# A change to a kernel

A Trainium2 kernel in raw Bass. Each change is traced through the code before it is run; then its result is given, and at the end why.

## The inputs

From the reference program:

~~~python
kernel_name = 'mk_sandwich_d1_jaxref_r8_52352d'
_drawn_inputs = setup_inputs
def setup_inputs(seed: int=0):
    np.random.seed(seed)
    _w = jnp.asarray
    def _L0_attn_setup():
        import jax, jax.numpy as jnp
        import numpy as np
        import math
        B, T, E = (2, 256, 256)
        G, QPG, D = (4, 4, 128)
        def sinusoidal_pe(t, d, dtype):
            pos = jnp.arange(t, dtype=jnp.float32)[:, None]
            i = jnp.arange(0, d, 2, dtype=jnp.float32)
            inv_freq = jnp.exp(-(jnp.log(10000.0) * i / d))
            ang = pos * inv_freq
            pe = jnp.zeros((t, d), dtype=jnp.float32)
            pe = pe.at[:, 0::2].set(jnp.sin(ang)).at[:, 1::2].set(jnp.cos(ang))
            return pe.astype(dtype)
        key = jax.random.key(seed)
        ks = jax.random.split(key, 6)
        s = lambda fan_in: 1.0 / math.sqrt(fan_in)
        return {'x': jax.random.normal(ks[0], (B, T, E), dtype=jnp.float32), 'wq': jax.random.uniform(ks[1], (E, G * QPG * D), jnp.float32, -s(E), s(E)), 'bq': jax.random.uniform(ks[2], (G * QPG * D,), jnp.float32, -s(E), s(E)), 'wkv': jax.random.uniform(ks[3], (E, 2 * G * D), jnp.float32, -s(E), s(E)), 'bkv': jax.random.uniform(ks[4], (2 * G * D,), jnp.float32, -s(E), s(E)), 'wo': jax.random.uniform(ks[5], (G * QPG * D, E), jnp.float32, -s(G * QPG * D), s(G * QPG * D))}
    _L0_attn_in = _L0_attn_setup()
    def _L0_ffn_setup():
        import jax, jax.numpy as jnp
        import numpy as np
        H = 256
        F = 176
        E = 64
        TOP_K = 6
        CAP = 64
        SCALE = 1.0
        F_SH = 2 * F
        B, S = (1, 256)
        key = jax.random.key(seed)
        ks = jax.random.split(key, 8)
        s = 0.02
        return {'hidden_states': jax.random.normal(ks[0], (B, S, H), jnp.float32), 'gate_w': jax.random.normal(ks[1], (E, H), jnp.float32) * s, 'w_gate': jax.random.normal(ks[2], (E, H, F), jnp.float32) * s, 'w_up': jax.random.normal(ks[3], (E, H, F), jnp.float32) * s, 'w_down': jax.random.normal(ks[4], (E, F, H), jnp.float32) * s, 'sh_gate': jax.random.normal(ks[5], (F_SH, H), jnp.float32) * s, 'sh_up': jax.random.normal(ks[6], (F_SH, H), jnp.float32) * s, 'sh_down': jax.random.normal(ks[7], (H, F_SH), jnp.float32) * s}
    _L0_ffn_in = _L0_ffn_setup()
    _d = {'L0_attn_x': _L0_attn_in['x'], 'L0_attn_wq': _L0_attn_in['wq'], 'L0_attn_bq': _L0_attn_in['bq'], 'L0_attn_wkv': _L0_attn_in['wkv'], 'L0_attn_bkv': _L0_attn_in['bkv'], 'L0_attn_wo': _L0_attn_in['wo'], 'L0_ffn_gate_w': _L0_ffn_in['gate_w'], 'L0_ffn_w_gate': _L0_ffn_in['w_gate'], 'L0_ffn_w_up': _L0_ffn_in['w_up'], 'L0_ffn_w_down': _L0_ffn_in['w_down'], 'L0_ffn_sh_gate': _L0_ffn_in['sh_gate'], 'L0_ffn_sh_up': _L0_ffn_in['sh_up'], 'L0_ffn_sh_down': _L0_ffn_in['sh_down']}
    _x0 = _d['L0_attn_x']
    _d['L0_attn_x'] = jax.random.normal(jax.random.fold_in(jax.random.key(seed), 1), (8, 512, 256), dtype=_x0.dtype)
    del _x0
    return _d
def setup_inputs(seed=0):
    import zlib
    import numpy as np
    out = dict(_drawn_inputs(seed))
    spreads = {}
    factors = {'L0_attn_bq': 2.822,
     'L0_ffn_gate_w': 3.506,
     'L0_ffn_w_gate': 2.861,
     'L0_ffn_w_up': 2.748,
     'L0_ffn_w_down': 2.758}
    for name, (base, spread) in spreads.items():
        noise = np.random.default_rng([zlib.crc32(name.encode()), seed]).standard_normal(out[name].shape)
        drawn = base * np.exp(spread * noise) if base else spread * noise
        out[name] = jnp.asarray(drawn.astype(out[name].dtype))
    for name, factor in factors.items():
        out[name] = (out[name] * factor).astype(out[name].dtype)
    return out
~~~

## The kernel

This version passes the check below. Parts that the changes do not touch are left out, as marked.

~~~python
from contextlib import ExitStack
import concourse.bass as bass
from concourse import mybir
F32 = mybir.dt.float32
F32R = mybir.dt.float32r
BF16 = mybir.dt.bfloat16
I32 = mybir.dt.int32
U32 = mybir.dt.uint32
ALU = mybir.AluOpType
ACT = mybir.ActivationFunctionType
AX = mybir.AxisListType.X
P = 128
TOP_K = 6
CAP = 64
# ... lines 15 to 17 left out
class Chan:
    def __init__(self, bank, full, taken):
        self.bank, self.full, self.taken = bank, full, taken
def build(nc, x, wq, bqT, wkv, bkvT, wo, gwT, w_in, w_out, sgT, suT, sdT, consts, out):
    NB, T, E = x.shape
# ... lines 23 to 27 left out
    NE, F = 2 * w_in.shape[0], w_in.shape[4] // 2
# ... lines 29 to 36 left out
    TRASH = 2 * CAP
# ... lines 38 to 40 left out
    NP = NE // 2
# ... lines 42 to 45 left out
    firsts_dram = nc.dram_tensor("first_tokens", [1, NE // 2 * CAP], F32, kind="Internal").ap()
# ... lines 47 to 55 left out
    with ExitStack() as ctx:
        def sem(name):
            return ctx.enter_context(nc.semaphore(name))
        at = [0]
        base = nc.sbuf_usable_end - nc.sbuf_bytes_remaining
        at[0] = (base + 31) // 32 * 32
        def place(name, shape, dt):
            size = 4 if dt in (F32, F32R, I32, U32) else 2
            for n in shape[1:]:
                size *= n
            t = nc.alloc_sbuf_tensor_at(name, shape, dt, offset=at[0])
            at[0] += (size + 31) // 32 * 32
            return t
        weights_at = at[0]
        wq_h, wq_l = (place(f"wq_{s}", [P, EC, NQ * P], F32R) for s in "hl")
        wkv_h, wkv_l = (place(f"wkv_{s}", [P, EC, 2 * NG * P], F32R) for s in "hl")
        wkv_end = at[0]
        wo_h, wo_l = (place(f"wo_{s}", [P, NQ, E], F32R) for s in "hl")
        weights_end = at[0]
        sg_h, sg_l = (place(f"sg_{s}", [P, EC, FS], F32R) for s in "hl")
        su_h, su_l = (place(f"su_{s}", [P, EC, FS], F32R) for s in "hl")
        sd_h, sd_l = (place(f"sd_{s}", [P, NF, E], F32R) for s in "hl")
# ... lines 78 to 85 left out
        work_at = at[0]
        xn_h, xn_l = (place(f"xn_{s}", [P, EC, T], F32R) for s in "hl")
        k_both = place("k_both", [P, 2, NG, T], F32R)
        k_h, k_l = (k_both[:, s] for s in range(2))
        v_h, v_l = (place(f"v_{s}", [P, TT, NG * P], F32R) for s in "hl")
        heads_at = at[0]
        q_sum = place("q_sum", [P, T], F32)
        q_h, q_l = (place(f"q_{s}", [P, 2, T], F32R) for s in "hl")
# ... lines 94 to 96 left out
        pt_h, pt_l = (place(f"pt_{s}", [P, tri[TT]], F32R) for s in "hl")
# ... lines 98 to 100 left out
        heads_end = at[0]
        xio = place("xio", [P, TT, E], F32)
        stage_at = at[0]
        o_h, o_l = (place(f"o_{s}", [P, T], F32R) for s in "hl")
        ytr_at = at[0]
        ytr = place("ytr", [P, EC, T], F32)
        rows = place("rows", [P, TT, ROW], F32)
        x2_h, x2_l = (place(f"x2_{s}", [P, EC, HT], F32R) for s in "hl")
        sig = place("sig", [P, HT], F32)
        gated = place("act", [P, HT], F32)
        a_h, a_l = (place(f"a_{s}", [P, NF, HT], F32R) for s in "hl")
        stage_end = at[0]
        at[0] = ytr_at
        x2c_h, x2c_l = (place(f"x2c_{s}", [P, EC, HT], F32R) for s in "hl")
        at[0] = stage_end
# ... lines 116 to 121 left out
        keys = place("keys", [P, CAP + T], F32)
        first = place("first", [P, CAP], F32)
# ... lines 124 to 127 left out
        zero_f = keys[:, CAP:CAP + ROW]
# ... lines 129 to 132 left out
        end_at = at[0]
        assert end_at <= nc.sbuf_usable_end, (end_at, nc.sbuf_usable_end)
        at[0] = stage_at
        STG = 2048
        stage = [place(f"stage{i}", [P, STG], F32) for i in range(3)]
        assert at[0] <= stage_end
        at[0] = weights_at
        NW, NWA = 12, 8
        w_gu, w_dn, w_where = [], [], []
        for s in range(NW):
            if s == NWA:
                assert at[0] <= weights_end
                at[0] = work_at
            w_gu.append(place(f"w_gu{s}", [P, 2, EC, 2 * F], F32))
            w_dn.append(place(f"w_dn{s}", [P, 2, 2, E], F32))
            w_where.append(at[0])
        atr = [place(f"atr{i}", [P, 2, P], F32) for i in range(2)]
        assert at[0] <= heads_at
        at[0] = w_where[NWA - 1]
        firsts = [place("firsts0", [P, NP // 2, CAP], F32)]
        assert at[0] <= weights_end
        at[0] = heads_end
        firsts.append(place("firsts1", [P, NP // 2, CAP], F32))
        assert at[0] <= stage_at
        at[0] = stage_at
        NX, ND = 8, 4
        dsum = [place(f"dsum{i}", [P, E], F32) for i in range(ND)]
        at[0] = stage_at
        gate_s, up_s = ([place(f"{n}{k}", [P, HT], F32) for k in range(2)] for n in ("gate_s", "up_s"))
        at[0] = heads_at
        sig_p, act_p = ([place(f"{n}{k}", [P, HT], F32) for k in range(2)] for n in ("sig_p", "act_p"))
        at[0] = heads_at
        xg = [place(f"xg{i}", [P, ROW], F32) for i in range(NX)]
        xt = [place(f"xt{i}", [P, EC, P], F32) for i in range(2)]
        ex = [place(f"ex{i}", [P, F], F32) for i in range(2)]
        half_w = [place(f"half_w{i}", [P, 1], F32) for i in range(2)]
        ag = [place(f"ag{i}", [P, F], F32) for i in range(2)]
        tok2 = place("tok2", [P, 2 * CAP], F32)
# ... lines 171 to 181 stand in the diff
        gated_b = place("act_b", [P, HT], F32)
        assert at[0] <= heads_end, (at[0], heads_end)
        at[0] = heads_at
        fa = [place(f"fa{b}", [P, TT, E], F32) for b in range(NB)]
        fstat = [place(f"fstat{i}", [P, TT, 6], F32) for i in range(2)]
        fmv = [place(f"fmv{i}", [P, TT, 2], F32) for i in range(2)]
        fnw = [place(f"fnw{b}", [P, 2, TT], F32) for b in range(NB)]
        assert at[0] <= end_at, (at[0], end_at)
        at[0] = weights_at
        fb = [place(f"fb{b}", [P, TT, E], F32) for b in range(NB)]
        assert at[0] <= weights_end
        at[0] = work_at
        fx = [place(f"fx{b}", [P, TT, E], F32) for b in range(NB)]
        assert at[0] <= heads_at
        RING = ("s0", "t0", "s1", "t1", "f")
        bank = {n: ctx.enter_context(nc.psum_tensor(f"bank_{n}", [P, 512], F32))
                for n in ("s0", "s1", "t0", "t1", "o", "y0", "y1", "f")}
        lanes = [(a_h, a_l, sig, gated), (ab_h, ab_l, sig_b, gated_b)]
        def plain(ap):
            return ap.bitcast(F32)
        dma_const, dma_zero, dma_x = sem("dma_const"), sem("dma_zero"), sem("dma_x")
        dma_stage = [sem(f"dma_stage{i}") for i in range(3)]
        dma_x2, dma_rows, dma_x2in = sem("dma_x2"), sem("dma_rows"), sem("dma_x2in")
        dma_ffn = [sem(f"dma_ffn{k}") for k in range(2)]
        dma_firsts, dma_firsts_in = sem("dma_firsts"), sem("dma_firsts_in")
        dma_w = [sem(f"dma_w{s}") for s in range(NW)]
        dma_g = [sem(f"dma_g{i}") for i in range(NX)]
        dma_s, dma_out = [sem(f"dma_s{i}") for i in range(2)], sem("dma_out")
        dma_f = [sem(f"dma_f{b}") for b in range(NB)]
        zero_made = sem("zero_made")
        consts_made = sem("consts_made")
        split_high, split_low, rest_low = sem("split_high"), sem("split_low"), sem("rest_low")
        rest_made = sem("rest_made")
        exp_made, row_inv, prob_made = (sem(n) for n in ("exp_made", "row_inv", "prob_made"))
        pt_high, values_in = (sem(n) for n in ("pt_high", "values_in"))
        o_high, o_low, out_in, y0_out, y1_out = (
            sem(n) for n in ("o_high", "o_low", "out_in", "y0_out", "y1_out"))
        pos_high, pos_low = sem("pos_high"), sem("pos_low")
        xn_high, v_high, x2_high = sem("xn_high"), sem("v_high"), sem("x2_high")
        var_made, inv_made = sem("var_made"), sem("inv_made")
        x_normed, y_normed, x2_made, x2_normed = (
            sem(n) for n in ("x_normed", "y_normed", "x2_made", "x2_normed"))
        top_made, mask_made, router_exp, weights_made = (
            sem(n) for n in ("top_made", "mask_made", "router_exp", "weights_made"))
        tanh_raw = sem("tanh_raw")
        tanh_made, gate_made, a_high, a_low = ([sem(f"{n}{k}") for k in range(2)]
                                               for n in ("tanh_made", "gate_made", "a_high", "a_low"))
        shift_made = sem("shift_made")
        tok_made, gates_out, gates_made = (sem(n) for n in ("tok_made", "gates_out", "gates_made"))
        slots_made, slots_turned, index_made = sem("slots_made"), sem("slots_turned"), sem("index_made")
# ... lines 232 to 239 stand in the diff
        ring = [Chan(bank[n], sem(f"{n}_full"), sem(f"{n}_taken")) for n in RING]
        BESIDE = {
            (0, 1): ("v", 0, 0), (1, 0): ("v", 0, 1), (3, 1): ("k", 1), (4, 2): ("v", 1, 0), (5, 2): ("x2t", 0),
            (6, 1): ("rt", 0), (6, 2): ("v", 1, 1), (7, 1): ("k", 2), (7, 2): ("mt", 0), (8, 0): ("gu", 0, 0),
            (8, 1): ("gu", 0, 1), (8, 2): ("gu", 0, 2), (9, 0): ("sd", 0), (9, 1): ("x2t", 1), (9, 2): ("rt", 1),
            (10, 0): ("mt", 1), (10, 1): ("gu", 1, 0), (10, 2): ("gu", 1, 1), (11, 0): ("k", 3),
            (11, 2): ("gu", 1, 2), (13, 1): ("sd", 1), (14, 0): ("tx", 0), (14, 1): ("tx", 1), (15, 0): ("k", 0)}
        QUIET = {
            (2, 3): ("stat1",), (3, 3): ("norm1",), (4, 1): ("stat2",), (5, 1): ("norm2",), (11, 0): ("statx",),
            (13, 1): ("normx",)}
        LATER = [(name, NB - 2, (k,)) for name in ("gu", "sd") for k in range(2)]
        TOKENS = ("x2t", "rt", "mt", "gu", "sd", "stat1", "norm1", "stat2", "norm2")
        AHEAD = ("tx", "statx", "normx")
        RING_ORDER = (("b", 3, 1), ("t", 0, 2), ("s", 3, 0), ("t", 3, 1), ("b", 0, 0), ("b", 1, 0), ("s", 2, 0),
                      ("t", 2, 1), ("s", 1, 0), ("t", 1, 1), ("s", 0, 0), ("b", 2, 0))
        V_ORDER, V_LATE = (3, 2, 1, 0), (2, 3)
        def due(steps, n, ph):
            b, h = divmod(n, NQ)
            if ph == 3 and steps is BESIDE:
                return ("q", n + 2) if n + 2 < N else None
            step = steps.get((h, ph))
            if step is None or n >= N:
                return None
            if step[0] in TOKENS:
                b -= 1
                if (step[0], b, step[1:2]) in LATER:
                    return None
            elif step[0] in AHEAD or step == ("k", 0):
                b += 1
            return (step[0], b, *step[1:]) if 0 <= b < NB else None
        def o_parts(n):
            return [slice(0, T)] if n < N - 1 else [slice(0, HT), slice(HT, T)]
# ... lines 272 to 275 left out
        def picks(n):
# ... lines 277 to 279 left out
            return (b, r) if 0 <= b < LAST and r < CAP // 8 else None
# ... lines 281 to 303 left out
        def use(*step):
            u, place_ = divmod(USE[step], len(ring))
            c = ring[place_]
            return c.bank, c.full, c.taken, u
# ... lines 308 to 341 left out
        def wq_parts(k):
            for c in range(EC):
                cols = slice(k * n, (k + 1) * n)
# ... lines 345 to 382 left out
        def sync_program(sp):
# ... lines 384 to 449 left out
            def load_pair(j):
# ... lines 451 to 454 left out
                for rows_ in (slice(0, SPREAD), slice(SPREAD, F2)):
# ... lines 456 to 474 left out
            sp.dma_start(firsts_dram.rearrange("o (j c) -> (o j) c", c=CAP), tok2[0:NE:2, 0:CAP]
# ... lines 476 to 478 left out
            n = NP // 2 * CAP
            for k in range(2):
                sp.dma_start(firsts[k][CAP:2 * CAP, :, :].rearrange("p j c -> p (j c)"),
                             firsts_dram[:, k * n:(k + 1) * n].to_broadcast([CAP, n])).then_inc(dma_firsts_in, 16)
            store_ffn(LAST, 1)
            store_ffn(LAST, 0)
            for j in range(NW, NP):
                load_pair(j)
            sp.wait_ge(dma_x2, 16 * NB)
            for b in range(NB):
                sp.wait_ge(down_in, NP // NW * NW + 1 + b * 5 // 8)
# ... lines 490 to 492 left out
            def store_out(b, parts=1):
                for k in range(parts):
                    q = slice(TT // parts * k, TT // parts * (k + 1))
# ... lines 496 to 498 left out
            for copy in range(2):
                sp.wait_ge(dma_s[copy], 16 * (NP // 2))
# ... lines 501 to 509 left out
        def tensor_program(pe):
            def mm(o, l, r, start=False, stop=False):
                return pe.matmul(o, l, r, start=start, stop=stop, skip_group_check=True)
            def mm3(o, l, r, start):
                mm(o, l[0], r[0], start=start)
                mm(o, l[0], r[1])
                return mm(o, l[1], r[0], stop=True)
# ... lines 517 to 563 left out
            def scores(n, i):
# ... lines 565 to 573 left out
                if i == 0:
                    mm(bk[:, 0:2 * P].rearrange("p (s k) -> p s k", s=2), q_h[:, r, 0:P], k_both[:, :, g, 0:P], start=True)
                    mm(bk[:, 0:P], q_l[:, r, 0:P], k_h[:, g, 0:P], stop=True).then_inc(full, 1)
# ... lines 577 to 589 left out
            def values(n, j):
# ... lines 591 to 601 left out
                mm3(bank["o"][:, j * P:T], [v[:, j, g * P:(g + 1) * P] for v in (v_h, v_l)],
                    [q[:, inv[j]:inv[j + 1]] for q in (pt_h, pt_l)], start=j == V_ORDER[0]).then_inc(values_in, 1)
            def project_out(n):
# ... lines 605 to 609 left out
                for i in range(TT):
# ... lines 611 to 613 left out
                    last = mm3(bank[f"y{i // 2}"][:, i % 2 * E:(i % 2 + 1) * E],
# ... lines 615 to 626 left out
            def route(b, k):
# ... lines 628 to 634 left out
                for i in range(2):
                    o_ = bk[:, 2 * i * NE:2 * (i + 1) * NE]
                    for c in range(EC):
                        xh, xl = (a[:, c, i * P:(i + 1) * P] for a in (x2h, x2l))
                        mm(o_, xh, gw[:, c, :, :].rearrange("p s n -> p (s n)"), start=c == 0)
                        last = mm(o_[:, 0:NE], xl, gw[:, c, 0, :], stop=c == EC - 1)
# ... lines 641 to 739 left out
            pe.transpose(bank["o"][:, 0:NE], tok2[0:NE, :], ident[0:NE, 0:NE])
            pe.transpose(bank["o"][:, NE:2 * NE], sct2[0:NE, :], ident[0:NE, 0:NE])
            pe.transpose(bank["o"][:, 2 * NE:3 * NE], aside2[0:NE, :], ident[0:NE, 0:NE]).then_inc(slots_turned, 1)
            shared_down(LAST, 0)
            def expert_turn(j):
                bk = bank[f"y{j % 2}"]
# ... lines 746 to 748 left out
                src = xg[j % NX][:, 0:E].rearrange("p (m c) -> p m c", c=EC)
                for c in range(EC):
                    last = pe.transpose(bk[:, c * P:(c + 1) * P], src[:, :, c], ident[:])
                last.then_inc(x_turned, 1)
            def expert_in(j):
                r, bk = j % 2, bank[f"s{j % 2}"]
                if j > 1:
                    pe.wait_ge(act_made, j - 1)
                pe.wait_ge(xt_made, j + 1)
                pe.wait_ge(dma_w[j % NW], 48 * (j // NW + 1))
                for u in range(2):
                    for c in range(EC):
                        last = mm(bk[u * CAP:(u + 1) * CAP, 0:2 * F], xt[r][:, c, u * CAP:(u + 1) * CAP],
                                  w_gu[j % NW][:, u, c, :], start=c == 0, stop=c == EC - 1)
                last.then_inc(gate_in, 1)
            def activations_turn(j):
                r, bk = j % 2, bank["of"[j % 2]]
                if j > 1:
                    pe.wait_ge(atr_made, j - 1)
                pe.wait_ge(act_made, j + 1)
                src = ag[r][:].rearrange("p (m c) -> p m c", c=2)
                for c in range(2):
                    last = pe.transpose(bk[0:F2, c * P:(c + 1) * P], src[:, :, c], ident[:])
                last.then_inc(act_turned, 1)
            def expert_out(j):
                r, bk = j % 2, bank[f"t{j % 2}"]
                if j > 1:
                    pe.wait_ge(d_made, j - 1)
                pe.wait_ge(atr_made, j + 1)
                for u in range(2):
                    for c in range(2):
                        last = mm(bk[u * CAP:(u + 1) * CAP, 0:E], atr[r][0:F2, c, u * CAP:(u + 1) * CAP],
                                  w_dn[j % NW][0:F2, u, c, :], start=c == 0, stop=c == 1)
# ... lines 782 to 790 stand in the diff
            for j in range(NP):
                if j + 1 < NP:
                    expert_in(j + 1)
                activations_turn(j)
                if j + 2 < NP:
                    expert_turn(j + 2)
                if j:
                    add_second(j - 1)
                expert_out(j)
            add_second(NP - 1)
        def scalar_program(act):
            def split(n):
                piece, src, hi, _, scale = parts[n]
                act.wait_ge(dma_stage[pieces[piece][0]], piece_in(piece))
                act.activation(hi, src, ACT.Copy, scale=scale).then_inc(split_high, 1)
            def xn_split(b, c):
                bk, full, _, u = use("tx", b, c)
                act.wait_ge(full, u + 1)
                act.activation(xn_h[:, c, :], bk[:], ACT.Copy).then_inc(xn_high, 1)
            def position(h_, step):
                _, _, taken, u = use(*step)
                act.wait_ge(taken, u + 1)
                act.activation(h_, sum_of(step), ACT.Copy).then_inc(pos_high, 1)
            def make_q(n):
                position(q_h[:, n % 2, :], ("q", n))
            def make_k(b, g):
                position(k_h[:, g, :], ("k", b, g))
            def make_v(b, half, s2):
                bk, full, _, u = use("v", b, half, s2)
                ng = NG // 2
                act.wait_ge(full, u + 1)
                act.activation(v_h[:, 2 * s2:2 * s2 + 2, half * ng * P:(half + 1) * ng * P],
                               bk[:].rearrange("p (s n) -> p s n", s=2), ACT.Copy).then_inc(v_high, 1)
# ... lines 824 to 830 left out
            def turned_high(n, j):
# ... lines 832 to 835 left out
                act.activation(pt_h[:, inv[j]:inv[j + 1]], bk[:, 0:(TT - j) * P], ACT.Copy
                               ).then_inc(pt_high, 1)
            def output_high(n):
                g = n % NQ // QPG
                act.wait_ge(values_in, 4 * n + 4)
                act.activation(o_h[:], bank["o"][:], ACT.Identity, bias=bkv_s[:, 2 * g + 1:2 * g + 2]
                               ).then_inc(o_high, 1)
            def y_out(b):
# ... lines 844 to 849 left out
                act.activation(rows[:, 0:2, 0:E], bank["y0"][:].rearrange("p (i e) -> p i e", i=2), ACT.Copy
                               ).then_inc(y0_out, 1)
            def turn_x2(b, k):
# ... lines 853 to 856 left out
                act.activation(x2_of(b, k)[0][:], bk[:].rearrange("p (c t) -> p c t", c=EC), ACT.Copy
# ... lines 858 to 871 left out
            def gate_high(b, k, n):
# ... lines 873 to 875 left out
                act.activation(lanes[lane][0][0:fn, n, :], lanes[lane][3][0:fn, :], ACT.Copy
# ... lines 877 to 880 left out
            def shared_down(b, k):
# ... lines 882 to 885 left out
                act.activation(ytr[:, k, :].rearrange("p (i e) -> p i e", i=2),
                               bk[:].rearrange("p (i e) -> p i e", i=2), ACT.Copy).then_inc(taken, 1)
# ... lines 888 to 938 left out
            def gate_out(step):
# ... lines 940 to 945 left out
                act.activation(gate_s[r][0:fn, :], bk[0:fn, 0:HT], ACT.Copy)
                act.activation(up_s[r][0:fn, :], bk[0:fn, HT:2 * HT], ACT.Copy, scale=0.5).then_inc(taken, 1)
                act.wait_ge(tanh_raw, step + 1)
                act.activation(s_, s_, ACT.Copy, bias=1.0).then_inc(gates_out, 1)
# ... lines 950 to 955 left out
            def gate_in_high(step):
# ... lines 957 to 960 left out
                act.activation(lanes[lane][0][0:fn, n, :], made[0:fn, :], ACT.Copy).then_inc(a_high[lane], 1)
# ... lines 962 to 978 left out
            for i in range(TT):
                last = act.activation(xio[:, i, :], xio[:, i, :], ACT.Identity, bias=shift[:, i:i + 1])
            last.then_inc(x2_made, 1)
            shared_down(L1, 1)
            gate_out(4)
            gate_in_high(3)
            gate_out(5)
            gate_in_high(4)
            shared_down(L1, 0)
            gate_out(6)
            gate_in_high(5)
            gate_out(7)
            gate_in_high(6)
            gate_out(8)
            gate_in_high(7)
            last_tanh()
            gate_in_high(8)
            shared_down(LAST, 1)
            gate_in_high(9)
            shared_down(LAST, 0)
            def expert_turn(j):
                act.wait_ge(x_turned, j + 1)
                act.activation(xt[j % 2][:, :, :].rearrange("p c n -> p (c n)"), bank[f"y{j % 2}"][:, 0:EC * P],
                               ACT.Copy).then_inc(xt_made, 1)
            def expert_act(j):
                act.wait_ge(gate_in, j + 1)
                act.activation(ex[j % 2][:], bank[f"s{j % 2}"][:, 0:F], ACT.Tanh, scale=0.5).then_inc(gate_tanh, 1)
            def activations_turn(j):
                act.wait_ge(act_turned, j + 1)
                act.activation(atr[j % 2][0:F2, :, :].rearrange("p c n -> p (c n)"), bank["of"[j % 2]][0:F2, 0:2 * P],
                               ACT.Copy).then_inc(atr_made, 1)
            def expert_out(j):
# ... lines 1011 to 1018 stand in the diff
            expert_turn(0)
            expert_turn(1)
            expert_act(0)
            for j in range(NP):
                if j + 1 < NP:
                    expert_act(j + 1)
                activations_turn(j)
                if j + 2 < NP:
                    expert_turn(j + 2)
                if j:
                    first_out(j - 1)
                expert_out(j)
            first_out(NP - 1)
            for b in range(NB):
                act.wait_ge(bias_made, b + 1)
                for k in range(TT if b < LAST else TT // 2):
                    act.activation(fa[b][:, k, :], fa[b][:, k, :], ACT.Identity, scale=fnw[b][:, 0, k:k + 1],
                                   bias=fnw[b][:, 1, k:k + 1]).then_inc(final_normed, 1)
        def vector_program(dve):
            steps = [0]
            def done(instruction):
                steps[0] += 1
                instruction.then_inc(vec_step, 1)
                dve.wait_ge(vec_step, steps[0])
            def split(n):
                _, src, hi, lo, scale = parts[n]
                dve.wait_ge(split_high, n + 1)
                dve.scalar_tensor_tensor(out=lo, in0=src, scalar=scale, in1=plain(hi), op0=ALU.mult, op1=ALU.subtract
                                         ).then_inc(split_low, 1)
            def variance(sources, statt, mvt, nwt):
                n = len(sources)
                for i, s_ in enumerate(sources):
                    last = dve.bn_stats(statt[:, i, :], s_)
                done(last)
# ... lines 1053 to 1062 left out
            def normed(o, s_, i):
                return dve.tensor_scalar(o, s_, mv[:, i, 0:1], nw[:, 0, i:i + 1], ALU.subtract, ALU.mult)
# ... lines 1065 to 1089 left out
            def xn_split(b, c):
                bk, _, taken, _ = use("tx", b, c)
                dve.wait_ge(xn_high, 2 * b + c + 1)
                dve.tensor_tensor(xn_l[:, c, :], bk[:], plain(xn_h[:, c, :]), ALU.subtract).then_inc(taken, 1)
# ... lines 1094 to 1105 left out
            def make_v(b, half, s2):
# ... lines 1107 to 1110 left out
                dve.tensor_tensor(l_, bk[:].rearrange("p (s n) -> p s n", s=2), plain(h_), ALU.subtract
# ... lines 1112 to 1133 left out
            def turned_low(n, j):
# ... lines 1135 to 1137 left out
                dve.tensor_tensor(l_, bk[:, 0:(TT - j) * P], plain(h_), ALU.subtract).then_inc(taken, 1)
            def output_low(n):
                g = n % NQ // QPG
                for cols in o_parts(n):
                    dve.wait_ge(o_high, n + 1)
                    dve.scalar_tensor_tensor(out=o_l[:, cols], in0=bank["o"][:, cols],
                                             scalar=bkv_s[:, 2 * g + 1:2 * g + 2], in1=plain(o_h[:, cols]),
                                             op0=ALU.add, op1=ALU.subtract).then_inc(o_low, 1)
            def y_out(b):
# ... lines 1147 to 1151 left out
                dve.tensor_copy(rows[:, 2:4, 0:E], bank["y1"][:].rearrange("p (i e) -> p i e", i=2)).then_inc(y1_out, 1)
            def turn_x2(b, k):
# ... lines 1154 to 1158 left out
                dve.tensor_tensor(x2l[:], bk[:].rearrange("p (c t) -> p c t", c=EC), plain(x2h[:]), ALU.subtract
                                  ).then_inc(taken, 1)
            def route(b, k):
                bk, full, taken, u = use("rt", b, k)
                k2 = slice(2 * k, 2 * k + 2)
# ... lines 1164 to 1168 left out
                done(dve.tensor_copy(left[:, :, 0:NE], halves[:, :, 1, :]))
# ... lines 1170 to 1173 left out
                done(last)
# ... lines 1175 to 1178 left out
                done(last)
                dve.tensor_scalar(mask[:, k2, :], left[:, :, 0:NE], -BIG, None, ALU.is_equal).then_inc(mask_made, 1)
            def turn_mask(b, k):
                bk, full, taken, u = use("mt", b, k)
                k2 = slice(2 * k, 2 * k + 2)
# ... lines 1184 to 1186 left out
                dve.scalar_tensor_tensor(out=keys[0:NE, CAP + k * HT:CAP + (k + 1) * HT], in0=key_row[0:NE, :],
# ... lines 1188 to 1190 left out
                done(dve.reciprocal(pinv[:, k2], psum_[:, k2]))
# ... lines 1192 to 1195 left out
            def pick(b, r):
# ... lines 1197 to 1201 left out
                done(dve.max(o_, span))
                if r < CAP // 8 - 1:
                    done(dve.match_replace(span, o_, span, 0.0))
                else:
                    done(dve.tensor_copy(keys[0:NE, 0:CAP], first[0:NE, :]))
            def gate_silu(b, k, n):
# ... lines 1208 to 1211 left out
                done(dve.scalar_tensor_tensor(out=s_, in0=s_, scalar=1.0, in1=bk[0:fn, 0:HT], op0=ALU.add,
# ... lines 1213 to 1239 left out
            dve.memset(keys[0:NE, 0:CAP], 0.0)
# ... lines 1241 to 1305 left out
            def y_block(i):
                return bank[f"y{i // 2}"][:, i % 2 * E:(i % 2 + 1) * E]
            def variance_half(blocks, k, statt, mvt):
                for i in half(k):
                    last = dve.bn_stats(statt[:, i, :], blocks(i))
                done(last)
# ... lines 1312 to 1314 left out
            def add_y(k):
# ... lines 1316 to 1319 left out
                done(last)
            def norm_half(k):
                dve.wait_ge(inv_made, VARS.index(("x2", LAST, k)) + 1)
                for i in half(k):
                    last = dve.tensor_scalar(rows[:, i, 0:E], xio[:, i, :], mv2[:, i, 0:1], nw2[:, 0, i:i + 1],
                                             ALU.subtract, ALU.mult)
# ... lines 1326 to 1345 left out
            for r in range(CAP // 8):
                pick(LAST, r)
            key = keys[0:NE, 0:CAP]
            slot = key_row[0:NE, 0:2 * CAP]
            for u in range(2):
                at_ = slice(u * CAP, (u + 1) * CAP)
                tok = dve.tensor_scalar(tok2[0:NE, at_], key, -1.0, float(NT), ALU.mult, ALU.add)
                if not u:
                    tok.then_inc(tok_made, 1)
                last = dve.scalar_tensor_tensor(out=aside2[0:NE, at_], in0=key, scalar=0.0, in1=slot[:, at_],
                                                op0=ALU.is_equal, op1=ALU.mult)
            done(last)
            done(dve.scalar_tensor_tensor(out=sct2[0:NE, :], in0=tok2[0:NE, :], scalar=copy_at[0:NE, 0:1],
                                          in1=aside2[0:NE, :], op0=ALU.add, op1=ALU.subtract))
            dve.scalar_tensor_tensor(out=aside2[0:NE, :], in0=sct2[0:NE, :], scalar=copy_at[0:NE, 1:2],
                                     in1=slot, op0=ALU.subtract, op1=ALU.add).then_inc(slots_made, 1)
            b, k, n = GATES[-1]
            bk, _, _, _ = use("gu", b, k, n)
            lane, fn = lane_of(b, k), FCH[n][1]
            high, low, s_, made = (t[0:fn] for t in lanes[lane])
            dve.wait_ge(gates_out, len(GATES))
            done(dve.scalar_tensor_tensor(out=s_, in0=s_, scalar=1.0, in1=bk[0:fn, 0:HT], op0=ALU.add, op1=ALU.mult))
            dve.wait_ge(gates_made, len(GATES) - 1)
            dve.wait_ge(a_low[lane], NF * nth(b, k))
            dve.scalar_tensor_tensor(out=made, in0=s_, scalar=0.5, in1=bk[0:fn, HT:2 * HT],
                                     op0=ALU.mult, op1=ALU.mult).then_inc(gates_made, 1)
            dve.wait_ge(slots_turned, 1)
            turned = bank["o"][:, 0:3 * NE].rearrange("p (k j two) -> p k j two", k=3, two=2)
            for u in range(2):
                at_ = slice(u * CAP, (u + 1) * CAP)
                dve.tensor_copy(idx_g[at_, :], turned[at_, 0, :, u])
            dve.tensor_copy(idx_s[0:CAP, :], turned[0:CAP, 1, :, 0])
            at_ = slice(CAP, 2 * CAP)
            dve.tensor_copy(second[at_, 0:2, :], turned[at_, 0:2, :, 1])
            dve.tensor_scalar(second[at_, 2, :], turned[at_, 2, :, 1], -1.0, None, ALU.mult).then_inc(index_made, 1)
            dve.wait_ge(index_made, 1)
            dve.wait_ge(a_high[lane], NF * nth(b, k) + n + 1)
            dve.wait_ge(a_low[lane], NF * nth(b, k) + n)
# ... lines 1384 to 1393 stand in the diff
                x_ = ex[r][:]
                dve.wait_ge(dma_g[j % NX], 16 * (j // NX + 1))
                for u in range(2):
                    q = slice(u * CAP, (u + 1) * CAP)
# ... lines 1398 to 1403 stand in the diff
                if j > 1:
                    dve.wait_ge(same_in, j - 1)
                at_ = slice(CAP, 2 * CAP)
                if not j:
                    dve.wait_ge(dma_firsts_in, 32)
                k, m = divmod(j, NP // 2)
                dve.tensor_scalar(same[r][at_, :], firsts[k][at_, m, :], second[at_, 0, j:j + 1], None,
                                  ALU.is_equal).then_inc(same_made, 1)
                dve.wait_ge(same_made, j + 1)
                if j > 1:
                    dve.wait_ge(act_turned, j - 1)
                dve.scalar_tensor_tensor(out=ag[r][:], in0=x_, scalar=half_w[r][:], in1=up, op0=ALU.mult,
                                         op1=ALU.mult).then_inc(act_made, 1)
# ... lines 1417 to 1422 stand in the diff
            def statistics(b):
                dve.wait_ge(sum_dve, b + 1)
                for k in range(TT):
                    last = dve.bn_stats(fstat[b % 2][:, k, :], fa[b][:, k, :])
                last.then_inc(stats_made, 1)
            def aggregates(b):
                for k in range(TT):
                    last = dve.bn_aggr(fmv[b % 2][:, k, :], fstat[b % 2][:, k, :])
                last.then_inc(var_made, 1)
            def bias(b):
                dve.wait_ge(inv_made, len(VARS) + b + 1)
                dve.scalar_tensor_tensor(out=fnw[b][:, 1, :], in0=fmv[b % 2][:, :, 0:1].rearrange("p i o -> p (i o)"),
                                         scalar=-1.0, in1=fnw[b][:, 0, :], op0=ALU.mult, op1=ALU.mult
                                         ).then_inc(bias_made, 1)
            def residual_out(b, parts=1):
                for k in range(parts):
                    dve.wait_ge(final_normed, TT * b + TT // parts * (k + 1))
                    if b == 0:
                        dve.wait_ge(dma_x2in, 16 * NB)
                    q = slice(TT // parts * k, TT // parts * (k + 1))
                    dve.tensor_tensor(fa[b][:, q, :], fa[b][:, q, :], fx[b][:, q, :], ALU.add).then_inc(final_made, 1)
            for b in range(NB):
                add_sums(b)
                statistics(b)
                if b > 1:
                    residual_out(b - 2)
                if b:
                    bias(b - 1)
                dve.wait_ge(stats_made, b + 1)
                aggregates(b)
            bias(LAST)
            residual_out(LAST - 1)
            own = slice(TT // 2, TT)
            for k in range(TT)[own]:
                last = dve.tensor_scalar(fa[LAST][:, k, :], fa[LAST][:, k, :], fmv[LAST % 2][:, k, 0:1],
                                         fnw[LAST][:, 0, k:k + 1], ALU.subtract, ALU.mult)
            done(last)
            dve.wait_ge(final_normed, TT * LAST + TT // 2)
            for q in (slice(0, TT // 2), own):
                dve.tensor_tensor(fa[LAST][:, q, :], fa[LAST][:, q, :], fx[LAST][:, q, :], ALU.add).then_inc(final_made, 1)
        def gpsimd_program(pool):
            steps, variances = [0], [0]
            def done(instruction):
                steps[0] += 1
                instruction.then_inc(pool_step, 1)
                pool.wait_ge(pool_step, steps[0])
            def position(l_, h_, step):
                p_ = POS[step]
                pool.wait_ge(pos_high, p_ + 1)
                for cols in (slice(T - P, T), slice(0, T - P)):
                    pool.tensor_tensor(l_[:, cols], sum_of(step)[:, cols], plain(h_)[:, cols], ALU.subtract
# ... lines 1474 to 1484 left out
            def inverse_root(mvt, nwt, n):
# ... lines 1486 to 1488 left out
                done(pool.tensor_scalar(y, mvt[:, 0:n, 1:2].rearrange("p i o -> p (i o)"), EPS, None, ALU.add))
                pool.tensor_tensor(y, y, minus_half[:, 0:n], ALU.pow).then_inc(inv_made, 1)
            def inverse_root_half(mvt, nwt, k):
                variances[0] += 1
                pool.wait_ge(var_made, variances[0])
                q = slice(2 * k, 2 * k + 2)
                y = nwt[:, 0, q]
                done(pool.tensor_scalar(y, mvt[:, q, 1:2].rearrange("p i o -> p (i o)"), EPS, None, ALU.add))
# ... lines 1497 to 1501 left out
            def gate_low(b, k, n):
# ... lines 1503 to 1505 left out
                pool.tensor_tensor(al[0:fn, n, :], ac[0:fn, :], plain(ah[0:fn, n, :]), ALU.subtract
# ... lines 1507 to 1521 left out
            def split(i):
                if i < len(POOL_PARTS):
# ... lines 1524 to 1526 left out
                    pool.tensor_tensor(lo, src, plain(hi), ALU.subtract).then_inc(rest_low, 1)
            pool.memset(zero_f, 0.0).then_inc(zero_made, 1)
            done(pool.memset(minus_half[:], -0.5))
# ... lines 1530 to 1557 left out
            def gate_product(step):
# ... lines 1559 to 1562 left out
                done(pool.tensor_tensor(s_, s_, gate_s[r][0:fn, :], ALU.mult))
                pool.tensor_tensor(a_, s_, up_s[r][0:fn, :], ALU.mult).then_inc(gates_made, 1)
            def product_low(step):
# ... lines 1566 to 1569 left out
                pool.tensor_tensor(low, act_p[step % 2][0:fn, :], plain(high), ALU.subtract).then_inc(a_low[lane], 1)
# ... lines 1571 to 1573 left out
            gate_product(0)
            gate_product(1)
            gate_low(L1, 1, 0)
            product_low(0)
            gate_low(L1, 0, 0)
            product_low(1)
            for step in range(2, len(GATES) - 1):
                gate_product(step)
                if step > 2:
                    product_low(step - 1)
            product_low(len(GATES) - 2)
            for b, k, n in GATES[-3:-1]:
                pool.wait_ge(a_low[lane_of(b, k)], NF * nth(b, k) + n + 1)
            pool.wait_ge(index_made, 1)
            pool.wait_ge(dma_rows, 16 * NB)
            pool.wait_ge(dma_zero, NZ)
            def gather(j):
                if j >= NX:
                    pool.wait_ge(half_made, j - NX + 1)
                pool.indirect_dma_start(
                    xg[j % NX][:], None, table, bass.IndirectOffsetOnAxis(idx_g[:, j:j + 1].bitcast(U32), 0)
                ).then_inc(dma_g[j % NX], 16)
            def scatter(j):
                if j > 1:
                    pool.wait_ge(dma_s[j % 2], 16 * (j // 2))
                elif not j:
                    pool.wait_ge(dma_ffn[0], 16 * NB)
                    pool.wait_ge(dma_ffn[1], 16 * NB)
                pool.wait_ge(target_made, j + 1)
                pool.wait_ge(d_made, j + 1)
                pool.indirect_dma_start(
                    sums, bass.IndirectOffsetOnAxis(idx_s[:, j:j + 1].bitcast(U32), 0), dsum[j % ND][:], None,
                    compute_op=ALU.add).then_inc(dma_s[j % 2], 16)
# ... lines 1607 to 1615 stand in the diff
        @block.sync
        def _(e):
            sync_program(e)
        @block.gpsimd
        def _(e):
            gpsimd_program(e)
        @block.scalar
        def _(e):
            scalar_program(e)
        @block.vector
        def _(e):
            vector_program(e)
        @block.tensor
        def _(e):
            tensor_program(e)
def shape_constants(T, d, NT, cap):
    import numpy as np
    half = T // 2
    pos = np.arange(T, dtype=np.float32)[:, None]
    i = np.arange(0, d, 2, dtype=np.float32)
    inv_freq = np.exp(-(np.log(np.float32(10000.0)) * i / np.float32(d))).astype(np.float32)
    ang = (pos * inv_freq).astype(np.float32)
    pe = np.zeros((T, d), np.float32)
    pe[:, 0::2], pe[:, 1::2] = np.sin(ang), np.cos(ang)
    ident = np.eye(d, dtype=np.float32)
    pe_t = (pe.T * np.float32(float(d) ** -0.25)).astype(np.float32)
    keys = np.broadcast_to(-np.arange(half, dtype=np.float32), (d, half))
    copy_of = (np.arange(d) // 2 % 2 * (NT + 2 * cap)).astype(np.float32)
    copy_at = np.stack([copy_of, copy_of + NT], axis=1).astype(np.float32)
    causal = np.where(np.arange(d)[None, :] > np.arange(d)[:, None], MASKED, 0.0).astype(np.float32)
    return np.ascontiguousarray(np.concatenate([ident, pe_t, keys, causal, copy_at], axis=1))
def pairs_in(w_gate, w_up):
    import numpy as np
    both = np.concatenate([w_gate, w_up], axis=2)
# ... lines 1650 to 1654 left out
def kernel(**inputs):
# ... lines 1656 to 1660 left out
    B, T, E = x.shape
    nq = a["L0_attn_wq"].shape[1] // P
    arrays = {
# ... lines 1664 to 1675 left out
        "consts": shape_constants(T, P, B * T, CAP),
# ... lines 1677 to 1685 left out
~~~

## The check

Each version is built for the chip and then run in the instruction-level simulator with its race detector on. The run must end, and the outputs must be finite and agree with the reference within bounds. A version can fail by a data race, a semaphore race, a deadlock, NaN or inf, wrong values, a read of memory that it has not written, or a refusal by the build. The simulator fills memory that was never written with NaN and refuses most reads of bytes that still belong to an earlier tile.

## Change 1, to the kernel above

~~~diff
--- before.py
+++ after.py
@@ -171,11 +171,13 @@
         sct2 = place("sct2", [P, 2 * CAP], F32)
         aside2 = place("aside2", [P, 2 * CAP], F32)
         second = place("second", [P, 3, NP], F32)
-        same = [place(f"same{i}", [P, CAP], F32) for i in range(2)]
+        same = [place(f"same{i}", [P, CAP], F32R) for i in range(2)]
         twice = [place(f"twice{i}", [P, 1], F32) for i in range(2)]
         idx_g = place("idx_g", [P, NP], I32)
         idx_s = place("idx_s", [P, NP], I32)
         after_experts = at[0]
+        sec_h, sec_l = (place(f"sec_{s}", [P, E], F32R) for s in "hl")
+        at[0] = after_experts
         x2b_h, x2b_l = (place(f"x2b_{s}", [P, EC, HT], F32R) for s in "hl")
         ab_h, ab_l = (place(f"ab_{s}", [P, NF, HT], F32R) for s in "hl")
         sig_b = place("sig_b", [P, HT], F32)
@@ -232,8 +234,8 @@
         x_turned, xt_made, gate_in, gate_tanh, half_made, act_made, act_turned, atr_made, down_in, d_made = (
             sem(f"e_{n}") for n in ("x_turned", "xt_made", "gate_in", "gate_tanh", "half_made", "act_made",
                                     "act_turned", "atr_made", "down_in", "d_made"))
-        same_made, target_made, second_made, same_in = (
-            sem(f"e_{n}") for n in ("same_made", "target_made", "second_made", "same_in"))
+        same_made, target_made, second_high, second_low, same_in = (
+            sem(f"e_{n}") for n in ("same_made", "target_made", "second_high", "second_low", "same_in"))
         sum_dve, stats_made, bias_made, final_normed, final_made = (
             sem(n) for n in ("sum_dve", "stats_made", "bias_made", "final_normed", "final_made"))
         vec_step, pool_step = sem("vec_step"), sem("pool_step")
@@ -782,9 +784,10 @@
                 last.then_inc(down_in, 1)
             def add_second(j):
                 pe.wait_ge(same_made, j + 1)
-                pe.wait_ge(second_made, j + 1)
-                mm(bank[f"t{j % 2}"][0:CAP, 0:E], same[j % 2][CAP:2 * CAP, :], dsum[j % ND][CAP:2 * CAP, :], stop=True
-                   ).then_inc(same_in, 1)
+                pe.wait_ge(second_low, j + 1)
+                to, at_ = bank[f"t{j % 2}"][0:CAP, 0:E], slice(CAP, 2 * CAP)
+                mm(to, same[j % 2][at_, :], sec_h[at_, :])
+                mm(to, same[j % 2][at_, :], sec_l[at_, :], stop=True).then_inc(same_in, 1)
             expert_turn(0)
             expert_turn(1)
             expert_in(0)
@@ -1011,8 +1014,9 @@
                 if j >= ND:
                     act.wait_ge(dma_s[j % 2], 16 * ((j - ND) // 2 + 1))
                 act.wait_ge(down_in, j + 1)
-                act.activation(dsum[j % ND][CAP:2 * CAP, :], bank[f"t{j % 2}"][CAP:2 * CAP, 0:E], ACT.Copy
-                               ).then_inc(second_made, 1)
+                d_ = bank[f"t{j % 2}"][CAP:2 * CAP, 0:E]
+                act.activation(sec_h[CAP:2 * CAP, :], d_, ACT.Copy)
+                act.activation(dsum[j % ND][CAP:2 * CAP, :], d_, ACT.Copy).then_inc(second_high, 1)
             def first_out(j):
                 act.wait_ge(same_in, j + 1)
                 act.activation(dsum[j % ND][0:CAP, :], bank[f"t{j % 2}"][0:CAP, 0:E], ACT.Copy).then_inc(d_made, 1)
@@ -1384,10 +1388,15 @@
             dve.tensor_tensor(low[:, n, :], made, plain(high[:, n, :]), ALU.subtract).then_inc(a_low[lane], 1)
             def targets(j):
                 r, at_ = j % 2, slice(CAP, 2 * CAP)
-                done(dve.tensor_reduce(twice[r][at_, :], same[r][at_, :], AX, ALU.max))
+                done(dve.tensor_reduce(twice[r][at_, :], plain(same[r][at_, :]), AX, ALU.max))
                 dve.scalar_tensor_tensor(out=idx_s[at_, j:j + 1], in0=twice[r][at_, :], scalar=second[at_, 2, j:j + 1],
                                          in1=second[at_, 1, j:j + 1], op0=ALU.mult, op1=ALU.add
                                          ).then_inc(target_made, 1)
+            def second_rest(j):
+                at_ = slice(CAP, 2 * CAP)
+                dve.wait_ge(second_high, j + 1)
+                dve.tensor_tensor(sec_l[at_, :], bank[f"t{j % 2}"][at_, 0:E], plain(sec_h[at_, :]), ALU.subtract
+                                  ).then_inc(second_low, 1)
             def expert_act(j):
                 r, bk = j % 2, bank[f"s{j % 2}"]
                 gate, up = bk[:, 0:F], bk[:, F:2 * F]
@@ -1398,6 +1407,8 @@
                     e = E + 2 * j + u
                     last = dve.tensor_scalar(half_w[r][q, :], xg[j % NX][q, e:e + 1], 0.5, None, ALU.mult)
                 last.then_inc(half_made, 1)
+                if j > 1:
+                    second_rest(j - 2)
                 dve.wait_ge(half_made, j + 1)
                 dve.wait_ge(gate_tanh, j + 1)
                 dve.scalar_tensor_tensor(out=x_, in0=x_, scalar=1.0, in1=gate, op0=ALU.add, op1=ALU.mult)
@@ -1417,6 +1428,8 @@
             for j in range(NP):
                 expert_act(j)
                 targets(j)
+            second_rest(NP - 2)
+            second_rest(NP - 1)
             def add_sums(b):
                 dve.wait_ge(dma_f[b], 32)
                 dve.tensor_tensor(fa[b][:], fa[b][:], fb[b][:], ALU.add).then_inc(sum_dve, 1)
@@ -1607,9 +1620,9 @@
             for j in range(NX - 1):
                 gather(j)
             for j in range(NP):
-                scatter(j)
                 if j + NX - 1 < NP:
                     gather(j + NX - 1)
+                scatter(j)
             for b in range(NB):
                 inverse_root(fmv[b % 2], fnw[b], TT)
         block = ctx.enter_context(nc.Block())
~~~

### Trace

1. Diff, in order.
 - `same` becomes F32R.
 - `sec_h`, `sec_l` ([128, 256] F32R, single copies) are placed at `after_experts`, and the pointer is then rewound, so they share bytes with `x2b_h`.
 - Semaphore `second_made` is replaced by `second_high`, `second_low`.
 - PE `add_second` waits `second_low` and issues two matmuls, same×sec_h and same×sec_l, into bank t partitions 0..63.
 - ACT `expert_out` writes `sec_h`, then `dsum`, and increments `second_high`.
 - DVE `targets` reads `same` through `plain`; new `second_rest` writes `sec_l`. It is called as `second_rest(j - 2)` inside `expert_act(j)`, and twice after the loop.
 - Pool issues `gather(j + NX - 1)` before `scatter(j)`.

2. Placement. T=512 and HT is the 256-column half, so `x2b_h` is EC·HT·4 = 2·256·4 = 2048 bytes per partition. The pair takes 1024 + 1024 = 2048 bytes, exactly that buffer. The `heads_end` assert already covers it, and no total grows. Could `x2b_h` still be read at the first `sec_h` write? Its matmuls precede the expert loop on PE, and matmuls complete in program order. ACT writes only after `act.wait_ge(down_in, 1)`, a later PE matmul. DVE's own use of `x2b_h` fed the `x2b_l` that those matmuls consume. `sec_l` is written after `second_high` ≥ 1, which follows the same wait. `fa[b]` starts at `heads_at` and may cover these bytes. Its load lines are partly left out, but `sp.wait_ge(dma_s[copy], 16 * (NP // 2))` stands, for both copies, before the load that reaches these bytes. Each scatter follows `d_made`, hence `same_in`, hence the last read of the pair.

3. Who writes the operands first? `add_second` reads partitions 64..127 of `same`, `sec_h` and `sec_l`. DVE `tensor_scalar` writes `same[r][64:128]`, ACT writes `sec_h[64:128]`, and DVE writes `sec_l[64:128]`, all under F32R handles. No row outside 64..127 is read. `sec_h`'s write carries no increment; the next ACT instruction's `second_high` stands for it. Does that suffice? The Trainium skill's PSUM page states that the ScalarE queue is strict FIFO and that engine-attached updates fire on completion, so the second completion follows the first.

4. Reuse of the single copies. ACT iteration j runs `first_out(j-1)`, then `expert_out(j)`. For j=1, `first_out(0)` waits `same_in` ≥ 1, carried by the second of the two matmuls of `add_second(0)`. That matmul read `sec_l` and waited `second_low` ≥ 1, so DVE's read of `sec_h` is finished as well. ACT overwrites `sec_h` only afterwards. For `sec_l`, `second_rest(1)` waits `second_high` ≥ 2, which ACT raises after that same `same_in` wait. The middle trip j=16 has the same counts shifted: `same_in` ≥ 16 before `sec_h` for 16, `second_high` ≥ 17 before `sec_l`. Both buffers hold.

5. Does the delayed `second_rest` close a cycle? NE=64, so NP=32.
 - PE iteration 0 needs no second part: `expert_in(1)`, `activations_turn(0)`, `expert_turn(2)`, `expert_out(0)`. ACT then raises `second_high` to 1.
 - PE iteration 1: `expert_in(2)` needs `act_made` ≥ 1; `activations_turn(1)` needs `act_made` ≥ 2; then `add_second(0)` needs `second_low` ≥ 1. DVE gets there in `expert_act(2)` after `dma_g[2]` and the half weights, before its `gate_tanh` ≥ 3 and `same_in` ≥ 1 waits. That `same_in` wait sits behind the `second_rest(0)` it depends on, and `expert_in(2)` is issued before PE blocks.
 - Middle: `add_second(15)` in PE iteration 16 needs `second_rest(15)`, at the head of `expert_act(17)`; that needs `second_high` ≥ 16 from ACT iteration 15. `expert_act(16)`, before it, needs `same_in` ≥ 15, from PE iteration 15. Everything points backwards.
 - End: `expert_act(31)` issues `second_rest(29)`, then waits `same_in` ≥ 30, from `add_second(29)` in PE iteration 30. `add_second(30)` in iteration 31 takes `second_low` 31 from the first call after the loop. `expert_out(31)` gives `second_high` 32, and the final call gives 32 for `add_second(31)`. The totals agree at 32.

6. PSUM bank t. `second_rest(j)` reads t[j%2] partitions 64..127 after ACT has finished its two reads there. ACT next touches that bank in `first_out(j)`, behind `same_in` ≥ j+1. PE adds into partitions 0..63 only after `second_low` ≥ j+1. `expert_out(j+2)` on PE waits `d_made` ≥ j+1, later still. `expert_out(j+1)` uses the other t bank. No two engines overlap, even when counted by whole bank.

7. Accumulation. Both new matmuls have start false. Expert u=0 wrote partitions 0..63 with a start on c=0, setting the bits of columns 0..255. The u=1 start clears quadrants 64..127 only, because the Trainium skill's PSUM page gives the zero region as bank × written quadrants. So both products add onto the first expert's result. Then 0/1·(h + l) restores nearly fp32 values, since `sec_l` is PSUM minus the stored `sec_h`. The values stay within what the hi/lo split gives in the rest of the kernel.

8. Operand legality. In `second_rest`, one input is PSUM and one SBUF, both starting at partition 64, with a 4-byte output to SBUF. Each matmul has K=64 at row start 64, M=64 at column start 0, N=256 in one bank, and both operands F32R. Does F32R at row 64 break a rule? The TensorE page permits start partitions 0/32/64/96 and only says float32r forces col_grp; output starting at partition 0 needs no column offset. A further builder restriction is not printed, so a little doubt remains. `plain` on `same` gives `tensor_reduce` an fp32 view of exact 0 or 1.

9. `same` and `dsum` reuse. `same[r]` is rewritten in `expert_act(j)` after `same_in` ≥ j-1, covering both matmuls of `add_second(j-2)`. PE no longer reads `dsum`; its slots are guarded by `dma_s`, and `d_made` comes later on ACT than the upper half's write, so `scatter` sees both halves.

10. Pool reorder. `gather(7)` at j=0 fills an unused slot 7. At j=1, `gather(8)` overwrites `xg[0]`: it waits `half_made` ≥ 1 for DVE's read. For PE's transpose of slot 0, is `scatter(1)`'s wait missed? `scatter(0)`, earlier on the queue, waited `d_made` ≥ 1, and ACT raised that after `x_turned` ≥ 1. At j=24, `gather(31)` takes slot 7 (gather 23), after `scatter(23)`'s `d_made` ≥ 24. After that there is no gather. `dma_g` increments to 32 come after DVE passed 16, by `half_made`. `gather(j+7)` waits only for `half_made` j, already implied, so no new block precedes `scatter(j)`.

11. Weighing. No step produced a fault. The riskiest new access is ACT's overwrite of the single `sec_h`, closed by `act.wait_ge(same_in, j + 1)` in `first_out(j-1)`. The moved gather is closed by `pool.wait_ge(d_made, j + 1)` in the preceding scatter. The remaining doubt is a build rule on F32R at row 64. The forecast is a pass.

Verdict before the run: it passes the check (chance of passing: 85 in 100).

### Result

The version passed the check. It also gave the right result on a Trainium2 chip.

## Why change 1 passed

A near version failed with a data race:

~~~text
PsumBankConflict: PSUM bank conflict (core 0): DVE READ(bank_t0) and the earlier Activation READ(bank_t0) both use PSUM bank 2, partitions 64-95, and nothing orders them: the earlier instruction is Activation instruction #1588 and engine DVE is only synchronized with Activation instructions through #1587.
Prior Instruction I-6094 : ACT Activation out=[dt.float32@dsum0_142_set+16384:[[256, 64], [1, 256]]] in=[dt.float32@bank_t0_set+32768:[[512, 64], [1, 256]], 0, 1, 0] func=ActivationFunctionType.Copy 
[cut]
~~~

From that version to this one:

~~~diff
--- before.py
+++ after.py
@@ -1016,6 +1016,6 @@
                 act.wait_ge(down_in, j + 1)
                 d_ = bank[f"t{j % 2}"][CAP:2 * CAP, 0:E]
-                act.activation(sec_h[CAP:2 * CAP, :], d_, ACT.Copy).then_inc(second_high, 1)
-                act.activation(dsum[j % ND][CAP:2 * CAP, :], d_, ACT.Copy)
+                act.activation(sec_h[CAP:2 * CAP, :], d_, ACT.Copy)
+                act.activation(dsum[j % ND][CAP:2 * CAP, :], d_, ACT.Copy).then_inc(second_high, 1)
             def first_out(j):
                 act.wait_ge(same_in, j + 1)
~~~

The place most easily broken is bank `t{j % 2}`, partitions 64..127. ACT now reads it twice in `expert_out`, into `sec_h` and then into `dsum`, and DVE reads the same region again in `second_rest`. The PSUM page says that two engines on one bank and quadrant at once collide, reads against reads included.

What keeps them apart is `.then_inc(second_high, 1)` on the second activation, the one that writes `dsum`. DVE's `dve.wait_ge(second_high, j + 1)` then stands behind both reads. The `sec_h` write needs no increment of its own, because ScalarE's queue is strict FIFO and engine-attached updates fire on completion.

The near version put the increment on the `sec_h` activation, leaving the `dsum` copy after it without one. Its message names that pair: DVE READ(bank_t0) against Activation instruction #1588, I-6094, whose output is `dsum0`, with DVE synchronized only through #1587. Swapping which activation carries the increment is the only difference.

After that, `pe.wait_ge(second_low, j + 1)` holds PE's additions into the bank until DVE has read it. `act.wait_ge(same_in, j + 1)` in `first_out` holds back ACT's next access to the bank and the overwrite of the single `sec_h`; `second_high` carries the same order to `sec_l`.

The trace in hindsight. The forecast was right. Step 3 with step 6 decided it: the increment on the later activation covers both ACT reads, so `second_rest` starts after them, and PE waits for `second_low`. Step 4 closed the reuse of the single `sec_h` and `sec_l`, and step 10 the moved gather. Step 8 has one false citation: it is the PSUM page, not the TensorE page, that says float32r matmuls force col_grp; the forecast did not rest on it. Step 2 rested partly on left-out lines, for the loads of `fa[b]` and the earlier users of `x2b_h`. The result settles step 8's open doubt: the build took F32R operands starting at row 64, and the chip's result was right. Step 11 called the `sec_h` overwrite the riskiest access; the run that failed broke at the bank instead, which step 6 had covered.

To carry over. When a change adds a second ScalarE read of a PSUM bank and quadrant that another engine reads next, check that the awaited increment shows the last of those reads finished, as one on that read or on a later ScalarE activation or drain does; an increment on the first alone leaves a read-against-read bank conflict.
